# Routed expert phase: the number of output staging buffers, and how the loads of pair numbers are ordered against the sends

A Trainium2 kernel in raw Bass, reviewed for correctness before it was run.

## The reference

~~~python
import numpy as np
import jax
import jax.numpy as jnp
def _softmax(x, axis=-1):
    return jax.nn.softmax(x, axis=axis)
def _gelu(x):
    return jax.nn.gelu(x, approximate=True)
def _silu(x):
    return jax.nn.silu(x)
def _sigmoid(x):
    return jax.nn.sigmoid(x)
def _layernorm(x, axis=-1, eps=1e-05):
    m = jnp.mean(x, axis=axis, keepdims=True)
    v = jnp.var(x, axis=axis, keepdims=True)
    return (x - m) / jnp.sqrt(v + eps)
def _scatter_add(tgt, idx, src, axis=0):
    return tgt.at[idx].add(src)
def _segment_sum(src, seg, n):
    return jax.ops.segment_sum(src, seg, n)
kernel_name = 'mk_adj_ffn_d1_adj_r2_8495fe'
def setup_inputs(seed: int=0):
    np.random.seed(seed)
    _w = jnp.asarray
    def _rec_inputs():
        import jax
        import jax.numpy as jnp
        _gk = jax.random.key(seed)
        x = -0.000929 + 1 * jax.random.normal(jax.random.fold_in(_gk, 1), (128, 128, 128), jnp.float32)
        _w = (1.0 + jnp.arange(128, dtype=jnp.float32)) ** (-0.5)
        _w = _w / _w.mean()
        _pij = jnp.clip(0.0625 * _w[:, None] * _w[None, :], 0.0, 1.0)
        _a = jax.random.uniform(jax.random.fold_in(_gk, 2), (128, 128, 128)) < _pij
        _a = jnp.logical_or(_a, jnp.eye(128, dtype=bool))
        _af = _a.astype(jnp.float32)
        adj = _af
        return (x, adj)
    x, adj = _rec_inputs()
    def _L0_gnn_setup():
        import jax, jax.numpy as jnp
        import numpy as np
        B, N = (1, 2048)
        D_IN, D_OUT, H = (128, 128, 8)
        HD = D_OUT // H
        NEG = -9000000000000000.0
        def _xavier(key, shape):
            lim = np.sqrt(6.0 / (shape[0] + shape[1])).astype(np.float32)
            return jax.random.uniform(key, shape, jnp.float32, -lim, lim)
        key = jax.random.key(seed)
        ks = jax.random.split(key, 8)
        x = jax.random.normal(ks[0], (B, N, D_IN), jnp.float32)
        adj = (jax.random.uniform(ks[1], (B, N, N)) < 0.05).astype(jnp.float32)
        idx = jnp.arange(N)
        adj = adj.at[:, idx, idx].set(1.0)
        Wq = _xavier(ks[2], (D_IN, D_OUT))
        bq = jnp.zeros((D_OUT,), jnp.float32)
        Wk = _xavier(ks[3], (D_IN, D_OUT))
        bk = jnp.zeros((D_OUT,), jnp.float32)
        Wv = _xavier(ks[4], (D_IN, D_OUT))
        bv = jnp.zeros((D_OUT,), jnp.float32)
        Wo = _xavier(ks[5], (D_OUT, D_OUT))
        bo = jnp.zeros((D_OUT,), jnp.float32)
        return dict(x=x, adj=adj, Wq=Wq, bq=bq, Wk=Wk, bk=bk, Wv=Wv, bv=bv, Wo=Wo, bo=bo)
    _L0_gnn_all = _L0_gnn_setup()
    _L0_gnn_in = {k: v for k, v in _L0_gnn_all.items() if k in ('Wq', 'bq', 'Wk', 'bk', 'Wv', 'bv', 'Wo', 'bo')}
    del _L0_gnn_all
    def _L0_ffn_setup():
        import jax, jax.numpy as jnp
        import numpy as np
        B, S, D, F, E, K = (8, 1024, 128, 512, 8, 2)
        key = jax.random.key(seed)
        ks = jax.random.split(key, 10)
        s = 0.02
        return {'x': jax.random.normal(ks[0], (B, S, D), dtype=jnp.float32), 'Wr': jax.random.normal(ks[1], (D, E), dtype=jnp.float32) * s, 'W1s': jax.random.normal(ks[2], (D, F), dtype=jnp.float32) * s, 'b1s': jnp.zeros((F,), dtype=jnp.float32), 'W2s': jax.random.normal(ks[3], (F, D), dtype=jnp.float32) * s, 'b2s': jnp.zeros((D,), dtype=jnp.float32), 'W1p': jax.random.normal(ks[4], (E, D, F), dtype=jnp.float32) * s, 'b1p': jnp.zeros((E, F), dtype=jnp.float32), 'W2p': jax.random.normal(ks[5], (E, F, D), dtype=jnp.float32) * s, 'b2p': jnp.zeros((E, D), dtype=jnp.float32)}
    _L0_ffn_all = _L0_ffn_setup()
    _L0_ffn_in = {k: v for k, v in _L0_ffn_all.items() if k in ('Wr', 'W1s', 'b1s', 'W2s', 'b2s', 'W1p', 'b1p', 'W2p', 'b2p')}
    del _L0_ffn_all
    return {'x': x, 'adj': adj, 'L0_gnn_Wq': _L0_gnn_in['Wq'], 'L0_gnn_bq': _L0_gnn_in['bq'], 'L0_gnn_Wk': _L0_gnn_in['Wk'], 'L0_gnn_bk': _L0_gnn_in['bk'], 'L0_gnn_Wv': _L0_gnn_in['Wv'], 'L0_gnn_bv': _L0_gnn_in['bv'], 'L0_gnn_Wo': _L0_gnn_in['Wo'], 'L0_gnn_bo': _L0_gnn_in['bo'], 'L0_ffn_Wr': _L0_ffn_in['Wr'], 'L0_ffn_W1s': _L0_ffn_in['W1s'], 'L0_ffn_b1s': _L0_ffn_in['b1s'], 'L0_ffn_W2s': _L0_ffn_in['W2s'], 'L0_ffn_b2s': _L0_ffn_in['b2s'], 'L0_ffn_W1p': _L0_ffn_in['W1p'], 'L0_ffn_b1p': _L0_ffn_in['b1p'], 'L0_ffn_W2p': _L0_ffn_in['W2p'], 'L0_ffn_b2p': _L0_ffn_in['b2p']}
def reference(x, adj, L0_gnn_Wq, L0_gnn_bq, L0_gnn_Wk, L0_gnn_bk, L0_gnn_Wv, L0_gnn_bv, L0_gnn_Wo, L0_gnn_bo, L0_ffn_Wr, L0_ffn_W1s, L0_ffn_b1s, L0_ffn_W2s, L0_ffn_b2s, L0_ffn_W1p, L0_ffn_b1p, L0_ffn_W2p, L0_ffn_b2p):
    import jax
    import jax.numpy as jnp
    def _L0_gnn_ref(x, adj, Wq, bq, Wk, bk, Wv, bv, Wo, bo):
        import jax, jax.numpy as jnp
        import numpy as np
        B, N = (1, 2048)
        D_IN, D_OUT, H = (128, 128, 8)
        HD = D_OUT // H
        NEG = -9000000000000000.0
        def _xavier(key, shape):
            lim = np.sqrt(6.0 / (shape[0] + shape[1])).astype(np.float32)
            return jax.random.uniform(key, shape, jnp.float32, -lim, lim)
        b, n, _ = x.shape
        def split_heads(t):
            return t.reshape(b, n, H, HD).transpose(0, 2, 1, 3)
        q = split_heads(x @ Wq + bq)
        k = split_heads(x @ Wk + bk)
        v = split_heads(x @ Wv + bv)
        scores = jnp.einsum('bhqd,bhkd->bhqk', q, k) / np.float32(np.sqrt(HD))
        scores = jnp.where(adj[:, None, :, :] > 0, scores, jnp.float32(NEG))
        attn = jax.nn.softmax(scores, axis=-1)
        out = jnp.einsum('bhqk,bhkd->bhqd', attn, v)
        out = out.transpose(0, 2, 1, 3).reshape(b, n, D_OUT)
        return out @ Wo + bo
    def _L0_ffn_ref(x, Wr, W1s, b1s, W2s, b2s, W1p, b1p, W2p, b2p):
        import jax, jax.numpy as jnp
        import numpy as np
        B, S, D, F, E, K = (8, 1024, 128, 512, 8, 2)
        gelu = lambda t: jax.nn.gelu(t, approximate=False)
        shared = gelu(x @ W1s + b1s) @ W2s + b2s
        rw = jax.nn.softmax(x @ Wr, axis=-1)
        topw, topi = jax.lax.top_k(rw, K)
        topw = topw / jnp.sum(topw, axis=-1, keepdims=True)
        mask = jnp.sum(jax.nn.one_hot(topi, E, dtype=topw.dtype) * topw[..., None], axis=-2)
        h = gelu(jnp.einsum('bsd,edf->bsef', x, W1p) + b1p)
        priv = jnp.einsum('bsef,efd->bsed', h, W2p) + b2p
        routed = jnp.einsum('bsed,bse->bsd', priv, mask)
        return shared + routed
    x = x + _L0_gnn_ref(_layernorm(x, axis=-1), adj, L0_gnn_Wq, L0_gnn_bq, L0_gnn_Wk, L0_gnn_bk, L0_gnn_Wv, L0_gnn_bv, L0_gnn_Wo, L0_gnn_bo)
    x = x + _L0_ffn_ref(_layernorm(x, axis=-1), L0_ffn_Wr, L0_ffn_W1s, L0_ffn_b1s, L0_ffn_W2s, L0_ffn_b2s, L0_ffn_W1p, L0_ffn_b1p, L0_ffn_W2p, L0_ffn_b2p)
    return x
_drawn_inputs = setup_inputs
def setup_inputs(seed=0):
    import zlib
    import numpy as np
    out = dict(_drawn_inputs(seed))
    spreads = {'L0_gnn_bq': (0.0, 0.1),
     'L0_gnn_bk': (0.0, 0.8),
     'L0_gnn_bv': (0.0, 0.1),
     'L0_gnn_bo': (0.0, 0.1),
     'L0_ffn_b1s': (0.0, 0.386),
     'L0_ffn_b2s': (0.0, 0.1),
     'L0_ffn_b1p': (0.0, 0.521),
     'L0_ffn_b2p': (0.0, 0.1)}
    factors = {}
    for name, (base, spread) in spreads.items():
        noise = np.random.default_rng([zlib.crc32(name.encode()), seed]).standard_normal(out[name].shape)
        drawn = base * np.exp(spread * noise) if base else spread * noise
        out[name] = jnp.asarray(drawn.astype(out[name].dtype))
    for name, factor in factors.items():
        out[name] = (out[name] * factor).astype(out[name].dtype)
    return out
~~~

## The kernel before

This version passed the check below.

Parts that the change does not touch are left out, as marked.

~~~python
from contextlib import ExitStack
import concourse.bass as bass
from concourse import mybir
ALU = mybir.AluOpType
ACT = mybir.ActivationFunctionType
AX_X = mybir.AxisListType.X
F32 = mybir.dt.float32
U32 = mybir.dt.uint32
I32 = mybir.dt.int32
F16 = mybir.dt.float16
BF16 = mybir.dt.bfloat16
P = 128
NT = 128
GT = 4
NG = NT // GT
H = 8
HD = 16
VW = 2 * HD
HH = H // 2
NEG = -9000000000000000.0
EPS = 1e-5
E = 8
EA = E + 1
FC = 4
F = FC * P
TOP = 2
SHARED = E
UT = GT * P
WHOLE = TOP * NT * P // UT - E
HALF = UT // 2
NU = WHOLE + (TOP * NT * P - WHOLE * UT) // HALF + E
ROW = P + 2
REGION = NT * P + UT
assert REGION % P == 0 and (E - 1) * REGION // P + NT <= 2048
BLANK = E * REGION
SENT = NG - 3
KEPT = NG
LATE = 2
NIN = 8
ASKED = 1
SCALE_COLS = (NT + 1) * E
XS = 64.0
WS = 64.0
HS = 16.0
def attention_phase(nc, ctx, d, x_res, x_rows, row_words, logits, rt, row_sent, xT_dram, slots_dram):
    def sb(name, shape, dt=F32):
        return ctx.enter_context(nc.sbuf_tensor(name, shape, dt))
    def ps(name, shape, dt=F32):
        return ctx.enter_context(nc.psum_tensor(name, shape, dt))
    def sem(name):
        return ctx.enter_context(nc.semaphore(name))
# ... lines 52 to 74 left out
    QT = sb("QT", [P, 2, GT * P])
    KT = sb("KT", [P, 2, 2, GT * P])
    V = sb("V", [P, 2, GT, H, VW])
# ... lines 78 to 97 left out
    S = ps("S", [P, 4, 512])
    PT = ps("PT", [P, HH, P])
    OD = ps("OD", [P, 512])
    ON = ps("ON", [P, 512])
    M0 = ps("M0", [P, 512])
    S_heads = S[:, :, 0:2 * P].rearrange("p r (e k) -> p r e k", e=2)
    RANK = ON[:, H * VW:H * VW + GT * E].rearrange("p (j e) -> p j e", e=E)
# ... lines 105 to 116 left out
    def wait(eng, name, count):
        if not (isinstance(count, int) and count <= 0):
            eng.wait_ge(s[name], count)
    def set_up(eng, g):
        if not isinstance(g, int):
            eng.wait_ge(prep, 4)
    LAST_ROWS = {NG - 2: xnT, NG - 1: QT[:, 1]}
    def rows16(g):
        if isinstance(g, int) and g in LAST_ROWS:
            return LAST_ROWS[g][:, :].bitcast(F16).rearrange("p (j a c) -> p j a c", j=GT, a=2)
        return x16[:]
    def has(g, off=0, n=NG):
        return not isinstance(g, int) or 0 <= g - off < n
    M0_ORDER = [("aT", 2, "aT_sb"), ("out", 2, "x2_done"), ("xT", -1, "xT_sb"),
                ("Q", -1, "q_sb"), ("K", -1, "k_sb"), ("V", -1, "v_sb"), ("lg", 3, "lg_sb")]
    LAST = {(NG - 2, "aT"): S[:, 0], (NG - 2, "out"): S[:, 1], (NG - 1, "aT"): S[:, 2], (NG - 1, "out"): S[:, 3]}
    def last_bank(g, task):
        return LAST.get((g, task), M0) if isinstance(g, int) else M0
    def m0_free(pe, task, g):
        at = [t[0] for t in M0_ORDER].index(task)
        while True:
            at -= 1
            if at < 0:
                at, g = len(M0_ORDER) - 1, g - 1
                if isinstance(g, int) and g < -1:
                    return
            _, off, emptied = M0_ORDER[at]
# ... lines 144 to 150 left out
    def rows_turned(eng, g):
        if isinstance(g, int) and g in last_turned:
            eng.wait_ge(last_turned[g], GT * 16)
        else:
            wait(eng, "x2T_in", (g + 1) * GT * 16)
    NCONST = 13
# ... lines 157 to 160 left out
    def _(sp):
# ... lines 162 to 169 left out
        def load_x(g, q):
            if not isinstance(g, int) or g >= 2:
                sp.wait_ge(x_loaded[q], g // 2 * 16 if isinstance(g, int) else (g - q) * 8)
            sp.dma_start(x_res[:, bass.ds(g * GT, GT), :],
                         d["x"][bass.ds(g * GT, GT)].rearrange("b t c -> t b c")).then_inc(x_loaded[q], 16)
# ... lines 175 to 185 left out
        def turn_rows(g, q):
            done = last_turned[g] if isinstance(g, int) and g in last_turned else s["x2T_in"]
            for j in range(GT):
                sp.dma_start_transpose(xT[:, q, :, j * P:(j + 1) * P], rows16(g)[:, j].rearrange("p a c -> p (a c)"))\
# ... lines 190 to 220 left out
        for g in range(NG - 6, NG - 2):
            if g + 1 == NG - 2:
                keep_rows(g + 1)
                store_xT(g, g % 2)
                turn_rows(g + 1, (g + 1) % 2)
            else:
                store_xT(g, g % 2)
                keep_rows(g + 1)
# ... lines 229 to 248 left out
    def _(pool):
# ... lines 250 to 256 left out
        def norm1(g, q):
# ... lines 258 to 271 left out
            wait(pool, "xn_ready", g + 1)
            if isinstance(g, int) and g == 0:
                pool.wait_ge(prep, 11)
            pool.tensor_tensor(xg, xg, out_bias[:].unsqueeze(1).to_broadcast([P, GT, P]),
                               ALU.add).then_inc(s["bias_added"], 1)
        def split(g):
# ... lines 278 to 290 left out
            if g in LAST_ROWS:
                wait(pool, "v_ps", NG)
                wait(pool, "s_ps", NT)
            else:
                wait(pool, "x2T_in", g * GT * 16)
                wait(pool, "rows_kept", 16 * g)
# ... lines 297 to 307 left out
        def scatter(g, j, paced=None):
            if paced is not None and paced < NT:
                wait(pool, "s_ps", paced + 1)
            wait(pool, "slot_ready", g + 1)
            wait(pool, "rows_kept", 16 * (g + 1))
            if g:
                pool.wait_ge(row_sent[j], 16 * g)
            pool.indirect_dma_start(slots_dram, bass.IndirectOffsetOnAxis(ap=rt.pair_slot[:, g * GT + j, 0:1], axis=0),
                                    row_words[:, g * GT + j, :], None).then_inc(row_sent[j], 16)
        mask(0, 0)
# ... lines 318 to 341 left out
    def _(dve):
# ... lines 343 to 366 left out
        def stats1(g, q):
            set_up(dve, g)
            dve.wait_ge(x_loaded[q], (g // 2 + 1) * 16 if isinstance(g, int) else (g - q) * 8 + 16)
            wait(dve, "xn_ready", g - 1)
            wait(dve, "aggr1", g)
# ... lines 372 to 374 left out
        def gather1(g, q):
            wait(dve, "bn1_done", g + 1)
            if not isinstance(g, int):
                dve.memset(turn[:], 0.0)
            for j in range(GT):
# ... lines 380 to 452 left out
        def step(g, q):
            if isinstance(g, int) and g == -1:
                stats1(0, 0)
                gather1(0, 0)
# ... lines 457 to 460 left out
            for j in range(GT):
# ... lines 462 to 466 left out
                if j == 3 and has(g, 4):
                    place(g - 4, q, min(t - 2, NT) if isinstance(t, int) else t - 2)
                if has(t, 3, NT):
                    normalise(t - 3, g if j == 3 else g - 1, q if j == 3 else 1 - q, (j - 3) % GT)
                if j == 2 and has(g, -1):
                    keep_K(g + 1, 1 - q)
# ... lines 473 to 564 left out
    def _(pe):
# ... lines 566 to 568 left out
        def m0_task(task, g, q, step_g):
# ... lines 570 to 575 left out
            elif task in "QK":
                m0_free(pe, task, step_g)
                mm = pe.matmul(M0[:, :], (wq if task == "Q" else wk)[:], xnT[:], start=True, stop=True)
                mm.then_inc(s["q_ps" if task == "Q" else "k_ps"], 1)
            elif task == "V":
                m0_free(pe, task, step_g)
# ... lines 582 to 585 left out
            elif task == "aT":
                wait(pe, "norm_done", (g + 1) * GT)
                bank = last_bank(g, task)
                if bank is not M0:
                    wait(pe, "sub_done", NT)
                else:
                    m0_free(pe, task, step_g)
                for j in range(GT):
                    mm = pe.transpose(bank[:, j * P:(j + 1) * P], attn[:, q, j].rearrange("p h c -> p (h c)"), ident[:])
                mm.then_inc(s["aT_ps"], 1)
            elif task == "out":
                wait(pe, "aT_sb", g + 1)
                bank = last_bank(g, task)
                if bank is M0:
                    m0_free(pe, task, step_g)
                for j in range(GT):
                    mm = pe.matmul(bank[:, j * P:(j + 1) * P], attnT[:, j * P:(j + 1) * P], wo[:], start=True, stop=True)
                mm.then_inc(s["out_ps"], 1)
            elif task == "lg":
                rows_turned(pe, g)
                if isinstance(g, int) and g >= NG - 3:
                    wait(pe, "lg_sb", g)
                else:
                    m0_free(pe, task, step_g)
                for j in range(GT):
# ... lines 611 to 624 left out
        def step(g, q):
            for j in range(GT):
# ... lines 627 to 644 left out
                if j == 3 and has(g, 4):
                    rank(g - 4, q, min(t - 3, NT) if isinstance(t, int) else t - 3)
                if tasks[0] and has(tasks[0][1]):
                    m0_task(*tasks[0], g)
# ... lines 649 to 667 left out
                if has(t, 2, NT):
                    vq, vj = (q, j - 2) if j >= 2 else (1 - q, j + 2)
                    if vj == 0:
                        wait(pe, "v_sb", g + 1)
# ... lines 672 to 680 left out
        def turn_probs(half):
            if half == 0:
                wait(pe, "exp_done", NT)
                wait(pe, "pt_sb", 2 * (NT - 1))
            else:
                wait(pe, "pt_sb", 2 * (NT - 1) + 1)
            for h in range(HH):
# ... lines 688 to 721 left out
def router_phase(nc, ctx, d, f, rt, logits, row_words, row_sent, xT_dram, slots_dram):
    def sb(name, shape, dt=F32):
        return ctx.enter_context(nc.sbuf_tensor(name, shape, dt))
    def sem(name):
        return ctx.enter_context(nc.semaphore(name))
    CH = 8
    CT = NT // CH
# ... lines 729 to 733 left out
    NB = EA * FC
    bias_rows = sb("bias_rows", [NB, P])
    R = f.Y[:, :].rearrange("p b j c -> p b (j c)")
# ... lines 737 to 775 left out
    def _(pool):
        for g in range(SENT, KEPT):
# ... lines 778 to 781 left out
            for j in range(GT):
                pool.wait_ge(row_sent[j], 16 * g)
                pool.indirect_dma_start(slots_dram, bass.IndirectOffsetOnAxis(ap=rt.pair_slot[:, g * GT + j, 0:1], axis=0),
                                        row_words[:, g * GT + j, :], None).then_inc(row_sent[j], 16)
        for j in range(GT):
# ... lines 787 to 791 left out
    def _(pe):
# ... lines 793 to 806 left out
        for c in range(CH):
            for b in range(2):
                first, end = max(c * CT, b * NT // 2), (b + 1) * NT // 2
                if first < end:
                    pe.matmul(R_tiles[:, first:end], counts[:, c], rt.later[:, (first - c * CT) * E:(end - c * CT) * E],
                              start=False, stop=c == (CH if b else CH // 2) - 1)
        pe.matmul(totals, rt.ones[:], counts1, start=True, stop=False)
        for c in range(CH):
# ... lines 815 to 822 left out
            dve.wait_ge(routed, steps[0])
        def wide(v):
            return v.unsqueeze(2).to_broadcast([P, NT, E])
        def over_tiles(v):
            return v.unsqueeze(1).to_broadcast([P, NT, E])
        keys = over_tiles(rt.keys[:])
        then(dve.tensor_reduce(m2[:], logits[:], AX_X, ALU.max))
        dve.tensor_tensor(diff[:], m2[:], rt.top1[:], ALU.subtract).then_inc(diff_ready, 1)
        then(dve.tensor_tensor(eq, logits[:], wide(m2[:]), ALU.is_equal))
        then(dve.tensor_tensor(eq, eq, keys, ALU.mult))
        then(dve.tensor_reduce(key[:], eq, AX_X, ALU.max))
        dve.tensor_tensor(pick2, wide(key[:]), keys, ALU.is_equal).then_inc(pick2_ready, 1)
        dve.wait_ge(counts_ps, 1)
        dve.tensor_copy(counts, chunk_counts.unsqueeze(2).to_broadcast([P, CH, P])).then_inc(counts_sb, 1)
        dve.wait_ge(ranks_ps, 1)
        then(dve.tensor_tensor(eq, R_tiles, pick2, ALU.mult))
        with nc.allow_low_precision(reason="whole numbers below 2 ** 24"):
            then(dve.tensor_reduce(rt.pair_slot[:, :, 1], eq, AX_X, ALU.add))
        then(dve.tensor_copy(rt.tot[:], totals))
        dve.wait_ge(b2_loaded, 16)
class Ffn:
    def __init__(self, nc, ctx, logits):
        def ps(name, shape, dt=F32):
            return ctx.enter_context(nc.psum_tensor(name, shape, dt))
        def sb(name, shape, dt=F32):
            return ctx.enter_context(nc.sbuf_tensor(name, shape, dt))
        self.w1 = sb("w1", [P, 2, EA, F], F16)
        self.w2 = sb("w2", [P, 2, EA, FC, P], F16)
        self.biases = sb("biases", [P, EA, FC])
        self.b2 = logits[:, :, :].rearrange("p t e -> p (t e)").rearrange("p (e c) -> p e c", c=P)
        self.b2s = sb("b2s_rows", [P, P])
        self.scaled_by_act = FC - 1
        self.hid = sb("hid", [P, FC, F])
        self.Z = ps("Z", [P, FC, UT])
        self.Y = ps("Y", [P, 2, GT, P])
        self.B6 = ps("B6", [P, 512])
        self.B7 = ps("B7", [P, 512])
        self.h16 = sb("h16", [P, 2, 2, FC, F], F16)
        self.pieces = [self.h16[:, b] for b in range(2)]
        self.xT = sb("xTu", [P, 2, 2, UT], F16)
        self.ident = sb("ident_f", [P, P])
    def semaphores(self, nc, ctx, kind):
        def sem(name):
            return ctx.enter_context(nc.semaphore(f"{name}_{kind}"))
        self.xT_ready = [sem("xT_ready0"), sem("xT_ready1")]
        self.z_ps, self.gelu_done, self.hi_done, self.lo_done = sem("z_ps"), sem("gelu"), sem("hhi"), sem("hlo")
        self.y_ps, self.y_read = sem("y_ps"), sem("y_read")
        self.scaled = sem("scaled")
    def places_for_rows(self, nc, ctx, x_rows):
        spare = x_rows[:, :, :].rearrange("p t c -> p (t c)")
        at = NIN * 2 * UT
        self.rows_in = spare[:, 0:at].rearrange("p (n a t) -> p n a t", n=NIN, a=2)
        self.pair_of = [spare[:, at + n * 2 * GT:at + (n + 1) * 2 * GT].bitcast(U32) for n in range(NIN)]
        self.turned = [ctx.enter_context(nc.semaphore(f"rows_turned{n}")) for n in range(NIN)]
        self.numbers_in = [ctx.enter_context(nc.semaphore(f"numbers_in{n}")) for n in range(NIN)]
    def ask_for_rows(self, sp, unit_start, slots_dram, u, n, w):
        row = sp.value_load(unit_start[0:1, bass.ds(u, 1)], min_val=0, max_val=BLANK)
        sp.dma_start_transpose(self.rows_in[:, n, :, 0:w], slots_dram.bitcast(F16)[bass.ds(row, w), 0:2 * P])\
            .then_inc(self.turned[n], 16)
        sp.dma_start(self.pair_of[n][:, 0:w // P].unsqueeze(2),
                     slots_dram[bass.ds(row, w), P:P + 1].rearrange("(j p) o -> p j o", p=P),
                     allow_slow_non_contiguous=True).then_inc(self.numbers_in[n], 16)
    def piece(self, b):
        return self.pieces[b % len(self.pieces)]
    def bank(self, b, c):
        if b % 2 and c >= FC - 2:
            return (self.B6, self.B7)[c - (FC - 2)]
        return self.Z[:, c]
    def hidden(self, pe, u, e, b, w=UT):
        for c in range(FC):
            back = 2 if c >= FC - 2 else 1
            if not (isinstance(u, int) and u < back):
                pe.wait_ge(self.gelu_done, u * FC + (c + 1 - back * FC))
            for n, (k, m) in enumerate(((0, 0), (0, 1), (1, 0))):
                mm = pe.matmul(self.bank(b, c)[:, 0:w], self.w1[:, k, :, c * P:(c + 1) * P][:, e, :], self.xT[:, b, m, 0:w],
                               start=n == 0, stop=n == 2)
            mm.then_inc(self.z_ps, 1)
    def output(self, pe, u, e, b, w=UT):
        pe.wait_ge(self.lo_done, u * FC + FC)
        if not (isinstance(u, int) and u < 2):
            pe.wait_ge(self.y_read, u - 1)
        for j in range(w // P):
            for c in range(FC):
                for n, (k, m) in enumerate(((0, 0), (0, 1), (1, 0))):
                    mm = pe.matmul(self.Y[:, b % 2, j], self.piece(b)[:, k, c, j * P:(j + 1) * P], self.w2[:, m, :, c][:, e, :],
                                   start=c == 0 and n == 0, stop=c == FC - 1 and n == 2)
        mm.then_inc(self.y_ps, 1)
    def activate(self, act, u, bias, b, w=UT):
        def hi(c):
            act.wait_ge(self.gelu_done, u * FC + c + 1)
            if c == 0 and not (isinstance(u, int) and u < len(self.pieces)):
                act.wait_ge(self.y_ps, u + 1 - len(self.pieces))
            act.activation(self.piece(b)[:, 0, c, 0:w], self.hid[:, c, 0:w], ACT.Copy, scale=HS).then_inc(self.hi_done, 1)
        for c in range(FC):
            act.wait_ge(self.z_ps, u * FC + c + 1)
            if not (isinstance(u, int) and u == 0):
                act.wait_ge(self.lo_done, u * FC + (c + 1 - FC))
            if 0 < c <= self.scaled_by_act:
                hi(c - 1)
            act.activation(self.hid[:, c, 0:w], self.bank(b, c)[:, 0:w], ACT.Gelu, bias=bias[:, c:c + 1],
                           scale=1.0 / (XS * WS)).then_inc(self.gelu_done, 1)
        if self.scaled_by_act == FC:
            hi(FC - 1)
    def lows(self, dve, u, b, w=UT):
        for c in range(FC):
            if c < self.scaled_by_act:
                dve.wait_ge(self.hi_done, u * self.scaled_by_act + c + 1)
            else:
                dve.wait_ge(self.gelu_done, u * FC + c + 1)
                dve.tensor_scalar(self.piece(b)[:, 0, c, 0:w], self.hid[:, c, 0:w], HS, None, ALU.mult).then_inc(self.scaled, 1)
                dve.wait_ge(self.scaled, u * (FC - self.scaled_by_act) + c - self.scaled_by_act + 1)
            dve.scalar_tensor_tensor(out=self.piece(b)[:, 1, c, 0:w], in0=self.hid[:, c, 0:w], scalar=HS,
                                     in1=self.piece(b)[:, 0, c, 0:w], op0=ALU.mult, op1=ALU.subtract).then_inc(self.lo_done, 1)
def shared_phase(nc, ctx, d, f, rt, x_res, pair_weight, x_rows, row_words, row_sent, xT_dram, slots_dram):
    def sb(name, shape, dt=F32):
        return ctx.enter_context(nc.sbuf_tensor(name, shape, dt))
    def sem(name):
        return ctx.enter_context(nc.semaphore(name))
    NW = TOP * E
    NS = 4
# ... lines 943 to 946 left out
    FREED = 7
    STAGE = 12
# ... lines 949 to 970 left out
    U = NG
    w_src = [d["W1p"][e] for e in range(E)] + [d["W2p"][e].rearrange("(c p) d -> p c d", p=P) for e in range(E)]
    def w_parts(n):
        return [f.w1[:, k, n] if n < E else f.w2[:, k, n - E].rearrange("p c d -> p (c d)") for k in range(2)]
    def rows_gone(eng):
        for j in range(GT):
            eng.wait_ge(row_sent[j], 16 * (NG + FREED))
    @block.sync
    def _(sp):
# ... lines 980 to 982 left out
        def stage_weight(n):
            if n >= NS:
                sp.wait_ge(w_split, n - NS + 1)
            st = stage[:, n % NS]
            sp.dma_start(st if n < E else st.rearrange("p (c d) -> p c d", c=FC), w_src[n]).then_inc(w_staged[n % NS], 16)
        def blank_rows(at):
            sp.dma_start(slots_dram[bass.ds(at, UT), :].rearrange("(p j) c -> p j c", p=P),
                         blank[:].unsqueeze(1).to_broadcast([P, GT, ROW])).then_inc(blanked, 16)
        staged = 0
# ... lines 992 to 1013 left out
        for u in range(ASKED):
            f.ask_for_rows(sp, rt.unit_start, slots_dram, u, u, UT)
    @block.gpsimd
    def _(pool):
        pool.memset(blank[:, 0:P], 0)
        pool.memset(blank[:, P + 1:ROW], 0).then_inc(blank_ready, 1)
        def scatter(t, k):
            j = t % GT
            pool.wait_ge(row_sent[j], 16 * (k * NG + t // GT))
            pool.indirect_dma_start(slots_dram, bass.IndirectOffsetOnAxis(ap=rt.pair_slot[:, t, k:k + 1], axis=0),
                                    row_words[:, t, :], None).then_inc(row_sent[j], 16)
        for u in range(NG):
# ... lines 1026 to 1032 left out
    def _(pe):
        def unit(u, b):
            pe.wait_ge(f.xT_ready[b], u * 8 + 16 if b == 0 else u * 8 + 8)
            f.hidden(pe, u, SHARED, b)
            if not (isinstance(u, int) and u < 1):
                f.output(pe, u - 1, SHARED, 1 - b)
        unit(0, 0)
# ... lines 1040 to 1056 left out
    def _(dve):
# ... lines 1058 to 1081 left out
        def whole_units_of_experts():
            then(dve.tensor_scalar(upto[:], upto[:], float(WHOLE), None, ALU.min))
            then(dve.memset(whole[:, E:E + 1], 0.0))
            then(dve.tensor_copy(whole[:, 0:1], upto[:, 0:1]))
            then(dve.tensor_tensor(whole[:, 1:E], upto[:, 1:E], upto[:, 0:E - 1], ALU.subtract))
            then(dve.tensor_scalar(stride[:], whole[:, 0:E], -float(UT), float(REGION), ALU.mult, ALU.add))
        def rows_left_over():
            then(dve.scalar_tensor_tensor(out=need[:], in0=whole[:, 0:E], scalar=-float(UT), in1=count[:],
                                          op0=ALU.mult, op1=ALU.add))
            then(dve.tensor_scalar(need[:], need[:], float(HALF - 1), None, ALU.add))
            then(dve.tensor_copy(need_i[:], need[:]))
            then(dve.tensor_scalar(need_i[:], need_i[:], HALF.bit_length() - 1, None, ALU.logical_shift_right))
            then(dve.tensor_copy(need[:], need_i[:]))
            then(dve.tensor_scalar(last[:, 0:1], need[:, 0:1], float(WHOLE), None, ALU.add))
        def running_half_units(some):
            for e in some:
                then(dve.tensor_tensor(last[:, e:e + 1], last[:, e - 1:e], need[:, e:e + 1], ALU.add))
        def strides_of_half_units():
            then(dve.tensor_tensor(half_stride[:], whole[:, 1:E + 1], whole[:, 0:E], ALU.subtract))
            then(dve.tensor_scalar(half_stride[:], half_stride[:], float(UT), float(REGION), ALU.mult, ALU.add))
            then(dve.scalar_tensor_tensor(out=half_stride[:], in0=need[:], scalar=-float(HALF), in1=half_stride[:],
                                          op0=ALU.mult, op1=ALU.add))
            then(dve.tensor_scalar(first[:, 0:1], whole[:, 0:1], float(UT), -float(WHOLE * HALF), ALU.mult, ALU.add))
        def table_of_units():
            dve.wait_ge(c_loaded, 32)
            for units, ends, strides in ((slice(0, WHOLE), upto, stride), (slice(WHOLE, NU), last, half_stride)):
                n = units.stop - units.start
                then(dve.tensor_tensor(passed[:, units], ends[0:1].unsqueeze(1).to_broadcast([1, n, E]),
# ... lines 1110 to 1113 left out
            then(dve.tensor_reduce(expert_f[:], passed, AX_X, ALU.add))
            then(dve.tensor_reduce(start_f[:], terms, AX_X, ALU.add))
            then(dve.tensor_scalar(expert_f[:], expert_f[:], float(E - 1), None, ALU.min))
            then(dve.tensor_copy(rt.unit_expert[:], expert_f[:]))
        def starts_of_units():
            then(dve.tensor_scalar(start_f[:, WHOLE:NU], start_f[:, WHOLE:NU], first[0:1, 0:1], None, ALU.add))
            for units, rows in ((slice(0, WHOLE), UT), (slice(WHOLE, NU), HALF)):
                then(dve.scalar_tensor_tensor(out=start_f[:, units], in0=unit_ids[:, units], scalar=float(rows),
                                              in1=start_f[:, units], op0=ALU.mult, op1=ALU.add))
            then(dve.tensor_scalar(start_f[:], start_f[:], float(BLANK), None, ALU.min))
            dve.tensor_copy(rt.unit_start[:], start_f[:]).then_inc(units_listed, 1)
        def split_weight(n):
            hi, lo = w_parts(n)
            dve.wait_ge(w_staged[n % NS], 16 * (n // NS + 1))
            dve.tensor_scalar(hi, stage[:, n % NS], WS, None, ALU.mult).then_inc(w_hi, 1)
            dve.wait_ge(w_hi, n + 1)
            dve.scalar_tensor_tensor(out=lo, in0=stage[:, n % NS], scalar=WS, in1=hi,
                                     op0=ALU.mult, op1=ALU.subtract).then_inc(w_split, 1)
        dve.wait_ge(b2_in, 16)
        dve.tensor_tensor(f.b2, f.b2, f.b2s[:].unsqueeze(1).to_broadcast([P, E, P]), ALU.add).then_inc(b2_added, 1)
        split = 0
        for u in range(U):
            f.lows(dve, u, u % 2)
            if u >= 1:
                add(u - 1, 1 - u % 2)
            if u == 3:
                weights_of_pairs()
            if u == 4:
                units_of_experts()
            if u == 5:
                running_whole_units(range(1, E))
            if u == 6:
                whole_units_of_experts()
            if u == 7:
                rows_left_over()
            if u == 8:
                running_half_units(range(1, E))
            if u == 9:
                strides_of_half_units()
            if u == STAGE:
                rows_gone(dve)
                table_of_units()
            if u == STAGE + 1:
                experts_of_units()
            if u == STAGE + 2:
                starts_of_units()
            if u > STAGE and split < NW:
                split_weight(split)
                split += 1
        add(U - 1, 1)
def routed_phase(nc, ctx, d, f, x_rows, unit_expert, unit_start, slots_dram, pairs_dram):
    def sem(name):
        return ctx.enter_context(nc.semaphore(name))
    f.semaphores(nc, ctx, "r")
    spare = x_rows[:, :, :].rearrange("p t c -> p (t c)")
    NY = 2
    LEAD = 6
    f.xT, pair_of, turned, numbers_in = f.rows_in, f.pair_of, f.turned, f.numbers_in
    at = NIN * 2 * (UT + GT)
    y_sb = [spare[:, at + n * 2 * UT:at + (n + 1) * 2 * UT].bitcast(F32).rearrange("p (j c) -> p j c", c=P)
            for n in range(NY)]
    at += NY * 2 * UT
    f.pieces = f.pieces + [spare[:, at + n * 2 * FC * UT:at + (n + 1) * 2 * FC * UT].rearrange("p (k c t) -> p k c t", k=2, c=FC)
                           for n in range(2)]
    f.scaled_by_act = FC - 2
    sent = [sem(f"y_sent{n}") for n in range(NY)]
    block = ctx.enter_context(nc.Block())
    U = NU
    def whole_units(eng, unit):
        for u in range(NIN):
            unit(u, u, UT, UT)
        with eng.Fori(1, WHOLE // NIN) as r:
            for n in range(NIN):
                unit(NIN * r + n, n, UT, UT)
    def octets(eng, unit):
        whole_units(eng, unit)
        for n in range(NIN):
            unit(WHOLE + n, n, HALF, HALF if n >= LATE else UT)
        with eng.Fori(WHOLE // NIN + 1, NU // NIN) as r:
            for n in range(NIN):
                unit(NIN * r + n, n, HALF, HALF)
    def turns(u, n, buffers):
        return (u - n) * (16 // buffers)
    def early(u, n=0):
        return isinstance(u, int) and u < n
    @block.sync
    def _(sp):
        def load(u, n, w, w1):
            if not early(u, LEAD):
                sp.wait_ge(f.y_read, u + 1 - LEAD)
            if not early(u, ASKED):
                f.ask_for_rows(sp, unit_start, slots_dram, u, n, w)
        octets(sp, load)
    @block.gpsimd
    def _(pool):
        def send(u, n, w):
            pool.wait_ge(f.y_read, u + 1)
            pool.wait_ge(numbers_in[n], turns(u, n, NIN) + 16)
            for j in range(w // P):
                if j == 2 and u + LATE + 1 < U:
                    pool.wait_ge(f.z_ps, (u + LATE + 1) * FC + 3)
                pool.indirect_dma_start(
                    pairs_dram,
                    bass.IndirectOffsetOnAxis(ap=pair_of[n][:, j:j + 1], axis=0),
                    y_sb[n % NY][:, j], None,
                    bounds_check=TOP * NT * P - 1, oob_is_err=False).then_inc(sent[n % NY], 16)
        for u in range(NU):
            send(u, u % NIN, UT if u < WHOLE else HALF)
        for n in range(NY):
            pool.wait_ge(sent[n], 16 * (WHOLE * GT + (NU - WHOLE) * HALF // P) // NY)
    @block.tensor
    def _(pe):
        def expert(u):
            return pe.value_load(unit_expert[0:1, bass.ds(u, 1)], min_val=0, max_val=E - 1)
        chosen = [None] * NIN
        def unit(u, n, w, w1):
            pe.wait_ge(turned[n], turns(u, n, NIN) + 16)
            chosen[n] = expert(u)
            f.hidden(pe, u, chosen[n], n, w)
            if not early(u, LATE):
                e = chosen[(n - LATE) % NIN] if n >= LATE or isinstance(u, int) and u >= WHOLE + LATE else expert(u - LATE)
                f.output(pe, u - LATE, e, (n - LATE) % NIN, w1)
        whole_units(pe, unit)
        for u in range(WHOLE, U):
            unit(u, u % NIN, HALF, HALF if u >= WHOLE + LATE else UT)
        for u in range(U - LATE, U):
            f.output(pe, u, chosen[u % NIN], u % NIN, HALF)
    @block.scalar
    def _(act):
        def unit(u, n, w, w1):
            e = act.value_load(unit_expert[0:1, bass.ds(u, 1)], min_val=0, max_val=E - 1)
            f.activate(act, u, f.biases[:, e], n, w)
        octets(act, unit)
    @block.vector
    def _(dve):
        def sends_before(u, n, w):
            if w == UT:
                return turns(u, n, NY) * GT
            return turns(WHOLE, 0, NY) * GT + (turns(u, n, NY) - turns(WHOLE, 0, NY)) * (HALF // P)
        def keep_y(u, n, w):
            e = dve.value_load(unit_expert[0:1, bass.ds(u, 1)], min_val=0, max_val=E - 1)
            dve.wait_ge(f.y_ps, u + 1)
            if not early(u, NY):
                dve.wait_ge(sent[n % NY], sends_before(u, n % NY, w))
            dve.scalar_tensor_tensor(out=y_sb[n % NY][:, 0:w // P], in0=f.Y[:, n % 2, 0:w // P], scalar=1.0 / (HS * WS),
                                     in1=f.b2[:, bass.ds(e, 1)].to_broadcast([P, w // P, P]),
                                     op0=ALU.mult, op1=ALU.add).then_inc(f.y_read, 1)
        def unit(u, n, w, w1):
            f.lows(dve, u, n, w)
            if not early(u, LATE):
                keep_y(u - LATE, (n - LATE) % NIN, w1)
        octets(dve, unit)
        for u in range(U - LATE, U):
            keep_y(u, u % NIN, HALF)
def combine_phase(nc, ctx, x_res, pair_weight, pairs_dram, out):
    def sem(name):
        return ctx.enter_context(nc.semaphore(name))
    CT = 8
    NB = 3
    y = ctx.enter_context(nc.sbuf_tensor("y_pairs", [P, NB, TOP, CT, P], F32))
    loaded = [sem(f"pairs_in{n}") for n in range(NB)]
    first_added, both_added, stored = sem("first_added"), sem("both_added"), sem("stored")
    block = ctx.enter_context(nc.Block())
    steps = NT // CT
    pairs = pairs_dram[0:TOP * NT * P, :].rearrange("(k p t) c -> p k t c", k=TOP, p=P)
    @block.sync
    def _(sp):
        for i in range(steps):
            if i >= NB:
                sp.wait_ge(both_added, i - NB + 1)
            for k in range(TOP):
                sp.dma_start(y[:, i % NB, k], pairs[:, k, i * CT:(i + 1) * CT, :]).then_inc(loaded[i % NB], 16)
    @block.scalar
    def _(act):
        for i in range(steps):
            act.wait_ge(both_added, i + 1)
            act.dma_start(out[i * CT:(i + 1) * CT].rearrange("b t c -> t b c"),
                          x_res[:, i * CT:(i + 1) * CT, :]).then_inc(stored, 16)
        act.wait_ge(stored, 16 * steps)
    @block.vector
    def _(dve):
        for i in range(steps):
            dve.wait_ge(loaded[i % NB], 16 * TOP * (i // NB + 1))
            for k in range(TOP):
                if k:
                    dve.wait_ge(first_added, i + 1)
                for t in range(CT):
                    xt = x_res[:, i * CT + t, :]
                    ins = dve.scalar_tensor_tensor(out=xt, in0=y[:, i % NB, k, t],
                                                   scalar=pair_weight[:, i * CT + t, k:k + 1], in1=xt,
                                                   op0=ALU.mult, op1=ALU.add)
                ins.then_inc(both_added if k else first_added, 1)
class Routing:
    def __init__(self, nc, ctx):
        def sb(name, shape, dt=F32):
            return ctx.enter_context(nc.sbuf_tensor(name, shape, dt))
# ... lines 1310 to 1319 left out
        self.unit_expert = sb("unit_expert", [1, NU], I32)
        self.unit_start = sb("unit_start", [1, NU], I32)
def build(nc, d, out):
    xT_dram = nc.dram_tensor("xT_dram", (NG, P, 2, UT), F16).ap()
    slots_dram = nc.dram_tensor("slots_dram", (BLANK + UT, ROW), U32).ap()
    pairs_dram = nc.dram_tensor("pairs_dram", (TOP * NT * P, P), F32).ap()
    with ExitStack() as whole:
        def sb(name, shape, dt=F32, ctx=whole):
            return ctx.enter_context(nc.sbuf_tensor(name, shape, dt))
        x_res = sb("x_res", [P, NT, P])
        pair_weight = sb("pair_weight", [P, NT, TOP])
        with ExitStack() as mid:
# ... lines 1332 to 1335 left out
            row_sent = [mid.enter_context(nc.semaphore(f"row_sent{i}")) for i in range(GT)]
            with ExitStack() as ctx:
                attention_phase(nc, ctx, d, x_res, x_rows, row_words, logits, rt, row_sent, xT_dram, slots_dram)
            f = Ffn(nc, mid, logits)
            f.semaphores(nc, mid, "s")
            f.places_for_rows(nc, mid, x_rows)
            with ExitStack() as ctx:
                router_phase(nc, ctx, d, f, rt, logits, row_words, row_sent, xT_dram, slots_dram)
            with ExitStack() as ctx:
                shared_phase(nc, ctx, d, f, rt, x_res, pair_weight, x_rows, row_words, row_sent, xT_dram, slots_dram)
            with ExitStack() as ctx:
                routed_phase(nc, ctx, d, f, x_rows, rt.unit_expert, rt.unit_start, slots_dram, pairs_dram)
        with ExitStack() as ctx:
            combine_phase(nc, ctx, x_res, pair_weight, pairs_dram, out)
_INS = ["x", "adj"] + ["L0_gnn_" + n for n in ("Wq", "bq", "Wk", "bk", "Wv", "bv", "Wo", "bo")] + \
       ["L0_ffn_" + n for n in ("Wr", "W1s", "b1s", "W2s", "b2s", "W1p", "b1p", "W2p", "b2p")]
def kernel(**inputs):
# ... lines 1353 to 1369 left out
    for name, a in arrays.items():
        fed[f"in_{name}_dram"] = a
        d[name.split("_")[-1] if name in _INS else name] = nc.dram_tensor(
            f"in_{name}_dram", a.shape, _mybir.dt.from_np(a.dtype), kind="ExternalInput").ap()
    out = nc.dram_tensor("out_0_dram", (NT, P, P), _mybir.dt.float32, kind="ExternalOutput").ap()
# ... lines 1375 to 1378 left out
~~~

## The change

The routed phase stages each unit's expert output in `y_sb` before scattering it to `pairs_dram`. The change goes from two staging buffers to four, so the Vector engine can run further ahead of the scatters. With two buffers, the wait on `y_read` also showed that the old pair numbers were no longer in use. With four it does not, so the load of new pair numbers gets its own wait on the matching `sent` semaphore, placed after the row transpose so that the rows are not delayed.

~~~diff
--- before.py
+++ after.py
@@ -874,12 +874,14 @@
         self.rows_in = spare[:, 0:at].rearrange("p (n a t) -> p n a t", n=NIN, a=2)
         self.pair_of = [spare[:, at + n * 2 * GT:at + (n + 1) * 2 * GT].bitcast(U32) for n in range(NIN)]
         self.turned = [ctx.enter_context(nc.semaphore(f"rows_turned{n}")) for n in range(NIN)]
         self.numbers_in = [ctx.enter_context(nc.semaphore(f"numbers_in{n}")) for n in range(NIN)]
-    def ask_for_rows(self, sp, unit_start, slots_dram, u, n, w):
+    def ask_for_rows(self, sp, unit_start, slots_dram, u, n, w, after=None):
         row = sp.value_load(unit_start[0:1, bass.ds(u, 1)], min_val=0, max_val=BLANK)
         sp.dma_start_transpose(self.rows_in[:, n, :, 0:w], slots_dram.bitcast(F16)[bass.ds(row, w), 0:2 * P])\
             .then_inc(self.turned[n], 16)
+        if after is not None:
+            sp.wait_ge(*after)
         sp.dma_start(self.pair_of[n][:, 0:w // P].unsqueeze(2),
                      slots_dram[bass.ds(row, w), P:P + 1].rearrange("(j p) o -> p j o", p=P),
                      allow_slow_non_contiguous=True).then_inc(self.numbers_in[n], 16)
     def piece(self, b):
@@ -1165,9 +1167,9 @@
     def sem(name):
         return ctx.enter_context(nc.semaphore(name))
     f.semaphores(nc, ctx, "r")
     spare = x_rows[:, :, :].rearrange("p t c -> p (t c)")
-    NY = 2
+    NY = 4
     LEAD = 6
     f.xT, pair_of, turned, numbers_in = f.rows_in, f.pair_of, f.turned, f.numbers_in
     at = NIN * 2 * (UT + GT)
     y_sb = [spare[:, at + n * 2 * UT:at + (n + 1) * 2 * UT].bitcast(F32).rearrange("p (j c) -> p j c", c=P)
@@ -1193,17 +1195,26 @@
             for n in range(NIN):
                 unit(NIN * r + n, n, HALF, HALF)
     def turns(u, n, buffers):
         return (u - n) * (16 // buffers)
+    def sends_before(u, n, w):
+        if w == UT:
+            return turns(u, n, NY) * GT
+        return turns(WHOLE, 0, NY) * GT + (turns(u, n, NY) - turns(WHOLE, 0, NY)) * (HALF // P)
+    def sends_behind(u, n, w):
+        if isinstance(u, int):
+            return sends_before(u - NY, n % NY, UT if u - NY < WHOLE else HALF)
+        return sends_before(u, n % NY, w) - 16 * w // P
     def early(u, n=0):
         return isinstance(u, int) and u < n
     @block.sync
     def _(sp):
         def load(u, n, w, w1):
+            after = None if early(u, NIN) else (sent[n % NY], sends_behind(u, n, w))
             if not early(u, LEAD):
                 sp.wait_ge(f.y_read, u + 1 - LEAD)
             if not early(u, ASKED):
-                f.ask_for_rows(sp, unit_start, slots_dram, u, n, w)
+                f.ask_for_rows(sp, unit_start, slots_dram, u, n, w, after)
         octets(sp, load)
     @block.gpsimd
     def _(pool):
         def send(u, n, w):
@@ -1245,12 +1256,8 @@
             f.activate(act, u, f.biases[:, e], n, w)
         octets(act, unit)
     @block.vector
     def _(dve):
-        def sends_before(u, n, w):
-            if w == UT:
-                return turns(u, n, NY) * GT
-            return turns(WHOLE, 0, NY) * GT + (turns(u, n, NY) - turns(WHOLE, 0, NY)) * (HALF // P)
         def keep_y(u, n, w):
             e = dve.value_load(unit_expert[0:1, bass.ds(u, 1)], min_val=0, max_val=E - 1)
             dve.wait_ge(f.y_ps, u + 1)
             if not early(u, NY):
~~~

## The check

The check is the build for the chip, then a run in the instruction-level simulator with its race detector on. The run must end, and the outputs must be finite and agree with the reference within bounds. The ways it can end:

A. it passes
B. a data race: two accesses to the same memory (SBUF, PSUM or DRAM) that nothing orders, a PSUM bank conflict among them
C. a semaphore race: a wait that different increments can meet, or an increment or clear that is not ordered with a wait and can change what the wait sees
D. deadlock or hang: instructions wait on each other for ever, whether the build finds the cycle, the simulator stops, or the run times out
E. NaN or inf turns up in an output or on the way
F. wrong values: finite, but they differ from the reference by more than the check allows
G. a read of memory that was never written or still holds another tile's data, or an access out of bounds
H. the build refuses the kernel: no space, an operand or instruction that the hardware rules do not allow, or a check of the builder such as low-precision accumulation
I. the chip stops the program with an error

## The review, before the run

Constants: WHOLE = 56, NU = 80, NIN = 8, LATE = 2, LEAD = 6, UT = 512, HALF = 256. A whole unit makes 4 sends (+64 on its semaphore) and a half unit makes 2 (+32).

**`pair_of[n]`: SP writes it, the pool's indirect DMA reads it.** This is the place that deserves the least trust.
- Before, `sp.wait_ge(f.y_read, u + 1 - LEAD)` meant that `keep_y(u-6)` had run. With NY = 2 that had waited for the sends of u-8, the last user of `pair_of[n]`.
- With NY = 4, `keep_y(u-6)` proves only the sends of u-10, so the new wait carries the ordering. It needs every send on `sent[n % 4]` through u-8, which is `sends_before(u-4)`.
- Loop over whole units, u = 8r+n: u = 8 gives 128-64 = 64, so unit 0 is done. u = 12 gives 192-64 = 128, so units 0 and 4 are done. Both are right.
- Literal units 56 to 63: u = 56 gives `sends_before(52, 0, UT)` = 832, which is 13 units through 48. u = 60 gives `sends_before(56, 0, HALF)` = 896, which is 14 units through 52. u = 61 uses n % 4 = 1 and also gives 896. All are right.
- Loop over half units: u = 64 gives 896+64-32 = 928, which is 14 whole units plus unit 56. Right.
- Units 0 to 7 have no earlier reader in this phase. `early(u, NIN)` gives them no wait, and unit 0 was asked for in the shared phase.

**`y_sb[n % NY]`: DVE writes it, the send reads it.** `keep_y(u)` waits for `sends_before(u, n % NY, w)`, which now means the sends of u-4. The factor `16 // buffers` becomes 4, so `turns * GT` is 64 per four units. In `keep_y` the modulus maps correctly: u-2 = 8r-2 has n = 6, slot 2, and 8r-4 is divisible by 4. Units 0 to 3 skip the wait and have no predecessor. 56 and 8 are both multiples of 4.

**Mixed increments on `sent`.** The four sends of one unit share a semaphore, and no wait asks for a value inside a unit. Send(u-4) needs `y_read` from `keep_y(u-4)`, which waited for exactly the value SP waits for. No later send can therefore fill in for an unfinished one.

**`numbers_in[n]` and `turned[n]`.** A new pair load follows the completed send of u-8, which had waited on `numbers_in[n]`. A new transpose follows `y_read` of u-6, after PE consumed `turned[n]` of u-8. `rows_in[n]` is read only by `hidden`, so the transpose needs no send wait.

**Deadlock.** SP at u waits for send(u-8). That needs `y_read` of u-8, its numbers, and at `j == 2` the third `z_ps` of unit u-5. Rows through u-1 are already requested. PE, ACT and DVE can reach u-5 without unit u: `keep_y(u-8)` wants only send(u-12). No cycle.

**Final counts.** The pool waits for 16*(224+48)//4 = 1088 on each semaphore. Fourteen whole units give 896 and six half units give 192, so the sum matches before `combine_phase` reads `pairs_dram`.

**Space.** `y_sb` covers fp16 elements 8256 to 12352 and the extra pieces 12352 to 20544. The `x_rows` allocation is not shown. `row_words` scatters 128 tiles of 130 words, which implies about 33280 fp16 elements. The pieces move with `at += NY * 2 * UT`, and the float32 view starts at byte 16512, which is aligned. The second-choice scatters that read this memory must finish before unit 0's rows are fetched.

**PSUM and pieces.** `f.Y[:, n % 2]` keeps its literal 2 and its `y_read` guard. Reuse of pieces is still governed by `y_ps`.

**Build.** There are two more semaphores. `sends_before` moved outward with `turns`, `sent` and the constants in scope. The expressions passed to `wait_ge` are of kinds already used on other engines. Arithmetic on values is unchanged.

What remains is register pressure on SP and the parts of the file not shown.

A 89%, B 3%, C 2%, D 2%, E 0.5%, F 1%, G 0.5%, H 1.5%, I 0.5%

Forecast: A

## The result

The version passed the check. It also gave the right result on a Trainium2 chip.

## An earlier try

An earlier version of this change failed with a semaphore race:

~~~text
SemaphoreRace: SP (I-18264) waits for semaphore $236 y_sent0 >= 864, which can be met by Pool (I-8861) (incremented it to 784), Pool (I-8864) (incremented it to 800), Pool (I-8868) (incremented it to 816), Pool (I-8871) (incremented it to 832), Pool (I-8921) (incremented it to 848), Pool (I-8924) (incremented it to 864) and also by Pool (I-8861) (incremented it to 784), Pool (I-8864) (incremented it to 800), Pool (I-8868) (incremented it to 816), Pool (I-8871) (incremented it to 832), Pool (I-8928) (incremented it to 880), Pool (I-8931) (incremented it to 896): on hardware the wait may pass after either.
~~~

From that version to this one:

~~~diff
--- before.py
+++ after.py
@@ -1190,31 +1190,32 @@
     def octets(eng, unit):
         whole_units(eng, unit)
         for n in range(NIN):
             unit(WHOLE + n, n, HALF, HALF if n >= LATE else UT)
         with eng.Fori(WHOLE // NIN + 1, NU // NIN) as r:
             for n in range(NIN):
                 unit(NIN * r + n, n, HALF, HALF)
     def turns(u, n, buffers):
         return (u - n) * (16 // buffers)
-    def sends_before(u, n, w, units=NY):
-        n, done = n % NY, (units - NY) // NY
+    def sends_before(u, n, w):
         if w == UT:
-            return turns(u, n, NY) * GT - done * GT * 16
-        rows = HALF // P
-        sends = turns(WHOLE, 0, NY) * GT + (turns(u, n, NY) - turns(WHOLE, 0, NY)) * rows - done * rows * 16
-        return sends
+            return turns(u, n, NY) * GT
+        return turns(WHOLE, 0, NY) * GT + (turns(u, n, NY) - turns(WHOLE, 0, NY)) * (HALF // P)
+    def sends_behind(u, n, w):
+        if isinstance(u, int):
+            return sends_before(u - NY, n % NY, UT if u - NY < WHOLE else HALF)
+        return sends_before(u, n % NY, w) - 16 * w // P
     def early(u, n=0):
         return isinstance(u, int) and u < n
     @block.sync
     def _(sp):
         def load(u, n, w, w1):
-            after = None if early(u, NIN) else (sent[n % NY], sends_before(u, n, w, NIN))
+            after = None if early(u, NIN) else (sent[n % NY], sends_behind(u, n, w))
             if not early(u, LEAD):
                 sp.wait_ge(f.y_read, u + 1 - LEAD)
             if not early(u, ASKED):
                 f.ask_for_rows(sp, unit_start, slots_dram, u, n, w, after)
         octets(sp, load)
     @block.gpsimd
     def _(pool):
         def send(u, n, w):
             pool.wait_ge(f.y_read, u + 1)
~~~

## Which parts matter

Each of these was run through the same check:

- the change without its part at lines 882 to 882 (from `sp.dma_start(self.pair_of[n][:, 0:w // P].unsqueeze(2),`) of the kernel before: failed with a data race ("RaceCondition: Single-core race (core 0) / WRITE(x_rows) without proper synchronization with prior op READ(x_rows) that updates y_sent0 to 16, but this WRITE only waited on y_sent0 >= 0. The current op is SDMA packets on HWDGE queue of SP (qSPDynamicHW) engines 0,1,2,3,4,5,6,7,8,9,10,11,12,13,14,15 (#352 on engine 0). / Prior Instruction I-8097 :  PL DMACopy out=[dt.float32@pairs_dram_set:[[128, 32768], [1, 128]]] in=[dt.float32@x_rows_set+4128:[[16640, 128], [1, 128]], dt.uint32@x_rows_set+4096:[[16640, 128], [1, 1]], R[Pool_val_32767_8095]] queue=qPool")
- the change without its part at lines 1169 to 1169 (from `NY = 2`) of the kernel before: passed the check

## Why

**Pair numbers, `pair_of[n]`.** This is what the added wait protects.
- With `NY = 2`, `keep_y(u-6)` waited for the sends of u-8. SP's `sp.wait_ge(f.y_read, u + 1 - LEAD)` therefore also covered the last readers of `pair_of[n]`.
- With `NY = 4` it does not. At u = 8, SP waits for `y_read` >= 3, so for `keep_y(2)`, and `early(u, NY)` exempts `keep_y(0)` to `keep_y(3)` from any wait on `sent`.

The run without the new `wait_ge` shows this. The detector reports a write to `x_rows` that "only waited on y_sent0 >= 0".
- The prior reader raises y_sent0 to 16, so it is unit 0's first send. Its `x_rows_set+4096` is the first word of `pair_of[0]`, and `x_rows_set+4128` is the first word of `y_sb[0]`.
- SP writes only `rows_in` and `pair_of` in this phase, so the conflict is on `pair_of[0]`.
- The write is unit 8's. At u = 16, `y_read` >= 11 would already include `keep_y(4)`, which waited for 64.

**The value waited for.** The wait must cover every send through u-8 and must not fall inside a unit. A whole unit adds 64 and a half unit adds 32.

| u | value from `sends_behind` | sends covered |
|---|---|---|
| 8 | 128-64 = 64 | unit 0 |
| 52 | 832-64 = 768 | 12 whole units |
| 56 | 832 | 13 whole units |
| 60 | 896 | 14 whole units |
| 64 | 896+64-32 = 928 | 14 whole units and unit 56 |

The earlier try took one unit off using the size of the current unit. At u = 56 that is 896-32 = 864, but the unit to take off, unit 52, is whole and worth 64. The value 864 lies half way through unit 52's sends, which raise the count to 848, 864, 880 and 896. The four scatters may complete in any order, so different pairs of them can satisfy the wait, as the message says.

Both sets in that message contain all four increments from 784 to 832. Unit 48's sends were therefore complete either way: the wait was ambiguous, not too low. The literal branch now steps back to u-4 and picks UT or HALF by `u - NY < WHOLE`. In the loops the unit taken off has the size of the current unit: for u from 8 to 55, u-4 and u-8 are whole units. In 64 to 79 the unit taken off, u-4, is a half unit.

**Why a later send cannot fill in.** `send(52)` waits for `y_read` >= 53, so for `keep_y(52)`, which had already waited for 832. The same holds for every unit from 4 on, on its own semaphore, so every SP value can be met in only one way.

**Output buffers, `y_sb`.** `keep_y(u)` waits for `sends_before(u, n % NY, w)`, the sends of u-4. `turns` gives 4 per unit at four buffers, and WHOLE and NIN are multiples of 4. The pool's last wait, 16*(224+48)//4 = 1088, equals 14*64 + 6*32.

**No deadlock.** In SP's code the wait of unit u comes after unit u's transpose. The send it needs, u-8, wants numbers loaded eight units earlier and `z_ps` of unit u-5, whose rows SP asked for earlier. Moving the wait ahead of the transpose was not run.

**With two buffers and the new wait** the check passes. There the wait asks for the sends of u-4, which is stricter. So the wait alone does not break the check, and going to four buffers is what makes it necessary.

**Not settled.** No timing is shown, so whether four buffers are faster is open. What orders the earlier scatters out of `x_rows` before the enlarged region is written lies partly in lines left out. Only the passing check and the chip run speak for it.

## On a chip

The page "DMA: Bandwidth & Descriptors" says that two DMAs in flight on one semaphore can fill in for each other and that an intermediate value does not tell which data landed. To avoid that, this kernel relies on waits at unit boundaries and on the wait in `keep_y`, which holds back a unit's sends until the earlier sends on the same semaphore are complete. The chip run gave the right result, but nothing shown says how many completion orders it met.

## The review in hindsight

The forecast was right. The deciding steps were working out the literal units, "u = 56 gives `sends_before(52, 0, UT)` = 832, which is 13 units through 48", and the rule that "no wait asks for a value inside a unit". The first is exactly where the earlier try asked for 864, and the second is the property that try broke.

The review also named `pair_of[n]` as the place that deserves the least trust and said why two buffers had covered it. The run without the wait failed on that buffer.

It guessed about 33280 fp16 elements per partition for `x_rows`. The partition step of 16640 words in the race message agrees.

## What to carry to other kernels

When a buffer count grows, look for other buffers that were safe only because the smaller count made some wait imply their readers were done, and give each its own wait. When DMAs of one unit share a semaphore and units change size, work out the wait value at the first units after the change. A value inside a unit can be met by different DMAs, even when the data it guards is already ordered.
